# A change to a kernel

A Trainium2 kernel in Tile for eight cores. Each change is traced through the code before it is run; then its result is given, and at the end why.

## The reference

~~~python
import numpy as np
import jax
import jax.numpy as jnp
def _softmax(x, axis=-1):
    return jax.nn.softmax(x, axis=axis)
def _gelu(x):
    return jax.nn.gelu(x, approximate=True)
def _silu(x):
    return jax.nn.silu(x)
def _sigmoid(x):
    return jax.nn.sigmoid(x)
def _layernorm(x, axis=-1, eps=1e-05):
    m = jnp.mean(x, axis=axis, keepdims=True)
    v = jnp.var(x, axis=axis, keepdims=True)
    return (x - m) / jnp.sqrt(v + eps)
def _scatter_add(tgt, idx, src, axis=0):
    return tgt.at[idx].add(src)
def _segment_sum(src, seg, n):
    return jax.ops.segment_sum(src, seg, n)
kernel_name = 'mk_sandwich_d1_jaxref_r4_6669b2'
def setup_float32(seed: int=0):
    np.random.seed(seed)
    _w = jnp.asarray
    def _L0_attn_setup():
        import math
        import jax, jax.numpy as jnp
        import numpy as np
        B, S, D, H, DH = (2, 512, 256, 16, 64)
        INNER = H * DH
        def _l2norm(t):
            n = jnp.linalg.norm(t, axis=-1, keepdims=True)
            return t / jnp.maximum(n, 1e-12)
        key = jax.random.key(0)
        k0, k1, k2, k3 = jax.random.split(key, 4)
        x = jax.random.normal(k0, (B, S, D), dtype=jnp.float32)
        w_q = jax.random.normal(k1, (D, INNER), dtype=jnp.float32) * 0.02
        w_kv = jax.random.normal(k2, (D, 2 * INNER), dtype=jnp.float32) * 0.02
        w_out = jax.random.normal(k3, (INNER, D), dtype=jnp.float32) * 0.02
        b_out = jnp.zeros((D,), dtype=jnp.float32)
        scale_init = -math.log(math.log2(S ** 2 - S))
        scale = jnp.full((1, H, 1, 1), scale_init, dtype=jnp.float32)
        return {'x': x, 'w_q': w_q, 'w_kv': w_kv, 'w_out': w_out, 'b_out': b_out, 'scale': scale}
    _L0_attn_in = _L0_attn_setup()
    def _L0_ffn_setup():
        import jax, jax.numpy as jnp
        import numpy as np
        D_IN, D_HID = (256, 1024)
        def _ternary(key, shape):
            return jax.random.randint(key, shape, -1, 2).astype(jnp.float32)
        def _tlin(x, w, s):
            return jnp.einsum('bsi,oi->bso', x, w) * s
        key = jax.random.key(0)
        ks = jax.random.split(key, 12)
        inv = lambda fan: 1.0 / np.sqrt(fan).astype(np.float32)
        return {'x': jax.random.normal(ks[0], (4, 512, D_IN), dtype=jnp.float32), 'w1_w': _ternary(ks[1], (D_HID, D_IN)), 'w1_s': jax.random.uniform(ks[2], (D_HID,), dtype=jnp.float32) * inv(D_IN), 'w2_w': _ternary(ks[3], (D_HID, D_IN)), 'w2_s': jax.random.uniform(ks[4], (D_HID,), dtype=jnp.float32) * inv(D_IN), 'h1_w': _ternary(ks[5], (D_HID, D_HID)), 'h1_s': jax.random.uniform(ks[6], (D_HID,), dtype=jnp.float32) * inv(D_HID), 'h2_w': _ternary(ks[7], (D_HID, D_HID)), 'h2_s': jax.random.uniform(ks[8], (D_HID,), dtype=jnp.float32) * inv(D_HID), 'w3_w': _ternary(ks[9], (D_IN, D_HID)), 'w3_s': jax.random.uniform(ks[10], (D_IN,), dtype=jnp.float32) * inv(D_HID)}
    _L0_ffn_in = _L0_ffn_setup()
    _d = {'L0_attn_x': _L0_attn_in['x'], 'L0_attn_w_q': _L0_attn_in['w_q'], 'L0_attn_w_kv': _L0_attn_in['w_kv'], 'L0_attn_w_out': _L0_attn_in['w_out'], 'L0_attn_b_out': _L0_attn_in['b_out'], 'L0_attn_scale': _L0_attn_in['scale'], 'L0_ffn_w1_w': _L0_ffn_in['w1_w'], 'L0_ffn_w1_s': _L0_ffn_in['w1_s'], 'L0_ffn_w2_w': _L0_ffn_in['w2_w'], 'L0_ffn_w2_s': _L0_ffn_in['w2_s'], 'L0_ffn_h1_w': _L0_ffn_in['h1_w'], 'L0_ffn_h1_s': _L0_ffn_in['h1_s'], 'L0_ffn_h2_w': _L0_ffn_in['h2_w'], 'L0_ffn_h2_s': _L0_ffn_in['h2_s'], 'L0_ffn_w3_w': _L0_ffn_in['w3_w'], 'L0_ffn_w3_s': _L0_ffn_in['w3_s']}
    _x0 = _d['L0_attn_x']
    _d['L0_attn_x'] = jax.random.normal(jax.random.fold_in(jax.random.key(0), 1), (8, 512, 256), dtype=_x0.dtype)
    del _x0
    return _d
def reference_float32(L0_attn_x, L0_attn_w_q, L0_attn_w_kv, L0_attn_w_out, L0_attn_b_out, L0_attn_scale, L0_ffn_w1_w, L0_ffn_w1_s, L0_ffn_w2_w, L0_ffn_w2_s, L0_ffn_h1_w, L0_ffn_h1_s, L0_ffn_h2_w, L0_ffn_h2_s, L0_ffn_w3_w, L0_ffn_w3_s):
    def _L0_attn_ref(x, w_q, w_kv, w_out, b_out, scale):
        import math
        import jax, jax.numpy as jnp
        import numpy as np
        B, S, D, H, DH = (2, 512, 256, 16, 64)
        INNER = H * DH
        def _l2norm(t):
            n = jnp.linalg.norm(t, axis=-1, keepdims=True)
            return t / jnp.maximum(n, 1e-12)
        b, s, _ = x.shape
        h = scale.shape[1]
        q = (x @ w_q).reshape(b, s, h, -1).transpose(0, 2, 1, 3)
        kv = x @ w_kv
        k, v = jnp.split(kv, 2, axis=-1)
        k = k.reshape(b, s, h, -1).transpose(0, 2, 1, 3)
        v = v.reshape(b, s, h, -1).transpose(0, 2, 1, 3)
        q = _l2norm(q) * jnp.exp(scale)
        k = _l2norm(k)
        sim = jnp.einsum('bhid,bhjd->bhij', q, k)
        attn = jax.nn.softmax(sim, axis=-1)
        out = jnp.einsum('bhij,bhjd->bhid', attn, v)
        out = out.transpose(0, 2, 1, 3).reshape(b, s, h * out.shape[-1])
        return out @ w_out + b_out
    def _L0_ffn_ref(x, w1_w, w1_s, w2_w, w2_s, h1_w, h1_s, h2_w, h2_s, w3_w, w3_s):
        import jax, jax.numpy as jnp
        import numpy as np
        D_IN, D_HID = (256, 1024)
        def _ternary(key, shape):
            return jax.random.randint(key, shape, -1, 2).astype(jnp.float32)
        def _tlin(x, w, s):
            return jnp.einsum('bsi,oi->bso', x, w) * s
        h = jax.nn.silu(_tlin(x, w1_w, w1_s)) * _tlin(x, w2_w, w2_s)
        h = jax.nn.gelu(_tlin(h, h1_w, h1_s), approximate=False)
        h = jax.nn.gelu(_tlin(h, h2_w, h2_s), approximate=False)
        return _tlin(h, w3_w, w3_s)
    x = L0_attn_x
    x = x + _layernorm(_L0_attn_ref(_layernorm(x, axis=-1), L0_attn_w_q, L0_attn_w_kv, L0_attn_w_out, L0_attn_b_out, L0_attn_scale), axis=-1)
    x = x + _layernorm(_L0_ffn_ref(_layernorm(x, axis=-1), L0_ffn_w1_w, L0_ffn_w1_s, L0_ffn_w2_w, L0_ffn_w2_s, L0_ffn_h1_w, L0_ffn_h1_s, L0_ffn_h2_w, L0_ffn_h2_s, L0_ffn_w3_w, L0_ffn_w3_s), axis=-1)
    return x
_drawn_inputs = setup_float32
def setup_float32(seed=0):
    import zlib
    import numpy as np
    out = dict(_drawn_inputs(seed))
    spreads = {'L0_attn_b_out': (0.0, 0.1), 'L0_attn_scale': (-2.8902151584625244, 0.2)}
    factors = {}
    for name, (base, spread) in spreads.items():
        noise = np.random.default_rng([zlib.crc32(name.encode()), seed]).standard_normal(out[name].shape)
        drawn = base * np.exp(spread * noise) if base else spread * noise
        out[name] = jnp.asarray(drawn.astype(out[name].dtype))
    for name, factor in factors.items():
        out[name] = (out[name] * factor).astype(out[name].dtype)
    return out
def setup_inputs():
    return {k: jnp.asarray(v).astype(jnp.bfloat16) for k, v in setup_float32(0).items()}
def reference(**inputs):
    out = reference_float32(**{k: v.astype(jnp.float32) for k, v in inputs.items()})
    return jax.tree.map(lambda v: v.astype(jnp.bfloat16), out)
~~~

## The kernel

This version passes the check below.

~~~python
import concourse.bass as bass
from concourse import mybir
from concourse.masks import make_identity
AF = mybir.ActivationFunctionType
ALU = mybir.AluOpType
BF = mybir.dt.bfloat16
F32 = mybir.dt.float32
SHARD = ("core_a", "core_b", "hbm")
ALL = [list(range(8))]
PSUM = bass.MemoryType.PSUM
ENG = mybir.EngineType
def input_shard_spec():
    return {
        "L0_attn_x": (SHARD, None, None),
        "L0_ffn_w1_w": (SHARD, None),
        "L0_ffn_w2_w": (SHARD, None),
        "L0_ffn_h1_w": (SHARD, None),
        "L0_ffn_h2_w": (SHARD, None),
        "L0_ffn_w3_w": (None, SHARD),
    }
def kernel(tc, ins, outs):
    nc = tc.nc
    I = {k.replace("L0_", ""): v[tuple(slice(None) for _ in v.shape)] for k, v in ins.items()}
    out = outs[0]
    from contextlib import ExitStack
    with ExitStack() as ctx:
        cst = ctx.enter_context(tc.tile_pool(name="cst", bufs=1))
        x_sb = cst.tile([128, 4, 256], BF, name="x_sb")
        x_d = I["attn_x"][0].rearrange("(t p) d -> p t d", p=128)
        nc.sync.dma_start(out=x_sb[:, 0:2, :], in_=x_d[:, 0:2, :])
        nc.scalar.dma_start(out=x_sb[:, 2:4, :], in_=x_d[:, 2:4, :])
        wq = cst.tile([128, 2, 1024], BF, name="wq")
        wk = cst.tile([128, 2, 1024], BF, name="wk")
        wv = cst.tile([128, 2, 1024], BF, name="wv")
        wq_d = I["attn_w_q"].rearrange("(k p) n -> p k n", p=128)
        wkv_d = I["attn_w_kv"].rearrange("(k p) n -> p k n", p=128)
        nc.sync.dma_start(out=wq[:, :, 0:512], in_=wq_d[:, :, 0:512])
        nc.scalar.dma_start(out=wk[:, :, 0:512], in_=wkv_d[:, :, 0:512])
        nc.sync.dma_start(out=wv[:, :, 0:512], in_=wkv_d[:, :, 1024:1536])
        nc.sync.dma_start(out=wq[:, :, 512:1024], in_=wq_d[:, :, 512:1024])
        nc.sync.dma_start(out=wk[:, :, 512:1024], in_=wkv_d[:, :, 512:1024])
        nc.sync.dma_start(out=wv[:, :, 512:1024], in_=wkv_d[:, :, 1536:2048])
        raw12 = cst.tile([128, 512], BF, name="raw12")
        rawh1 = cst.tile([128, 1024], BF, name="rawh1")
        rawh2 = cst.tile([128, 1024], BF, name="rawh2")
        raw3 = cst.tile([128, 2, 128], BF, name="raw3")
        nc.sync.dma_start(out=raw12[:, 0:256], in_=I["ffn_w1_w"])
        nc.sync.dma_start(out=raw12[:, 256:512], in_=I["ffn_w2_w"])
        nc.sync.dma_start(out=rawh1[:], in_=I["ffn_h1_w"])
        nc.sync.dma_start(out=rawh2[:], in_=I["ffn_h2_w"])
        nc.sync.dma_start(out=raw3[:], in_=I["ffn_w3_w"].rearrange("(a p) i -> p a i", p=128))
        wo = cst.tile([128, 8, 256], BF, name="wo")
        nc.sync.dma_start(out=wo[:], in_=I["attn_w_out"].rearrange("(k p) n -> p k n", p=128))
        ident = cst.tile([128, 128], BF, name="ident")
        make_identity(nc, ident[:])
        scl = cst.tile([128, 16], BF, name="scl")
        nc.gpsimd.dma_start(out=scl[:], in_=I["attn_scale"].rearrange("a h b c -> (a b c) h").to_broadcast([128, 16]))
        srow = cst.tile([34, 128], BF, name="srow")
        for n, nm in enumerate(("w1_s", "w2_s", "h1_s", "h2_s")):
            nc.sync.dma_start(out=srow[n * 8:n * 8 + 8, :], in_=I["ffn_" + nm].rearrange("(a p) -> a p", p=128))
        nc.sync.dma_start(out=srow[32:34, :], in_=I["ffn_w3_s"].rearrange("(a p) -> a p", p=128))
        bo = cst.tile([128, 256], BF, name="bo")
        nc.gpsimd.memset(bo[:], 0.0)
        nc.sync.dma_start(out=bo[0:1, :], in_=I["attn_b_out"].rearrange("(a n) -> a n", a=1))
        warm = cst.tile([128, 512], BF, name="warm")
        nc.vector.memset(warm[:], 0.0)
        ones1 = cst.tile([128, 128], BF, name="ones1")
        nc.vector.memset(ones1[:], 1.0)
        sel2 = cst.tile([128, 2], BF, name="sel2")
        nc.vector.memset(sel2[:], 0.0)
        nc.vector.memset(sel2[0:64, 0:1], 1.0)
        nc.vector.memset(sel2[64:128, 1:2], 1.0)
        nhalf = cst.tile([128, 4], F32, name="nhalf")
        nc.vector.memset(nhalf[:], -0.5)
        rbs = [cst.tile([128, 4, 128], BF, name=f"rb{i}") for i in range(2)]
        for t in rbs:
            nc.gpsimd.memset(t[:], 0.0)
        V = cst.tile([128, 4, 16, 65], BF, name="V")
        nc.gpsimd.memset(V[:, :, :, 64:65], 1.0)
        selT = cst.tile([128, 4, 128], BF, name="selT")
        G1 = cst.tile([128, 8, 512], BF, name="G1")
        G2 = cst.tile([128, 8, 1024], BF, name="G2")
        G3 = cst.tile([128, 8, 1280], BF, name="G3")
        loc1 = cst.tile([128, 512], BF, name="loc1")
        loc2 = cst.tile([128, 1024], BF, name="loc2")
        loc3 = cst.tile([128, 1280], BF, name="loc3")
        ev = [cst.tile([128, 8, 256], BF, name=f"ev{t}") for t in range(4)]
        ev.append(cst.tile([64, 8, 256], BF, name="ev4"))
        scol = cst.tile([128, 34], F32, name="scol")
        hs1 = cst.tile([128, 8], F32, name="hs1")
        s12 = cst.tile([128, 8], F32, name="s12")
        qk = ctx.enter_context(tc.tile_pool(name="qk", bufs=1))
        wrk = ctx.enter_context(tc.tile_pool(name="wrk", bufs=2))
        sml = ctx.enter_context(tc.tile_pool(name="sml", bufs=4))
        ps = ctx.enter_context(tc.tile_pool(name="ps", bufs=2, space=PSUM))
        evd = nc.dram_tensor("evd", [128, 8, 1024], BF)
        cc = ctx.enter_context(tc.collective(replica_groups=ALL, shared_outs=[G1[:], G2[:], G3[:]] + [e[:] for e in ev] + [evd[:]], sems=9))
        ctx.enter_context(tc.manual_schedule(engines={ENG.PE, ENG.Activation, ENG.DVE, ENG.Pool}))
        nc.scalar.preload_act_table_set("natural_log_exp_and_others")
        def pj(shape, dt, name):
            return ps.tile(shape, dt, name=name, tag="pj", bufs=3)
        def allgather(i, dst, src):
            cc.remote_dma_broadcast_einops(dst[:], src, remote_sem=cc.sems[i], repeat="R p f -> S p R f")
            cc.wait_inc(cc.sems[i], 16, acquire=[dst[:]])
        OT = qk.tile([128, 8, 512], BF, name="OT")
        qh = qk.tile([128, 8, 512], BF, name="qh")
        kh = qk.tile([128, 8, 512], BF, name="kh")
        wps = ps.tile([128, 512], F32, name="wps", tag="O", bufs=1)
        def warmup(n):
            for _ in range(n):
                nc.tensor.matmul(wps[:], lhsT=ones1[:], rhs=warm[:], start=True, stop=True)
        warmup(7)
        xnT = cst.tile([128, 2, 512], BF, name="xnT")
        raws, sqs, rTs, pts = {}, {}, {}, {}
        def Amm(g, i, tag="pj", lo=0, n=512):
            pp, a = i // 2, i % 2
            w = wk if a else wq
            p = 2 * g + pp
            if (a, p) not in pts:
                pts[a, p] = ps.tile([128, 512], F32, name="pt", tag=tag, bufs=3 if tag == "pj" else 2)
            pt = pts[a, p]
            for k in range(2):
                nc.tensor.matmul(pt[:, lo:lo + n], lhsT=w[:, k, p * 128:(p + 1) * 128], rhs=xnT[:, k, lo:lo + n], start=(k == 0), stop=(k == 1))
        def Aev(g, i):
            pp, a = i // 2, i % 2
            p = 2 * g + pp
            pt = pts.pop((a, p))
            raw = wrk.tile([128, 512], BF, name="raw", bufs=8)
            if g >= 1 and i == 3:
                nc.vector.tensor_copy(out=raw[:], in_=pt[:])
            else:
                nc.scalar.copy(raw[:], pt[:])
            raws[a, p] = raw
            sq = wrk.tile([128, 512], BF, name="sq", bufs=5)
            eng = nc.gpsimd if g >= 1 and i in (0, 1) else nc.vector
            eng.tensor_tensor(out=sq[:], in0=raw[:], in1=raw[:], op=ALU.mult)
            sqs[a, p] = sq
        def A(g, i, tag="pj"):
            Amm(g, i, tag)
            Aev(g, i)
        mv = cst.tile([128, 4, 2], F32, name="mv")
        xn = cst.tile([128, 4, 256], BF, name="xn")
        for c in range(2):
            sts = [sml.tile([128, 6], F32, name="st") for _ in range(2)]
            for t in range(2):
                nc.vector.bn_stats(out=sts[t][:], in_=x_sb[:, 2 * c + t, :])
            for t in range(2):
                nc.vector.bn_aggr(out=mv[:, 2 * c + t, :], in_=sts[t][:])
            for t in (2 * c, 2 * c + 1):
                nc.vector.tensor_scalar(out=xn[:, t, :], in0=x_sb[:, t, :], scalar1=mv[:, t, 0:1], scalar2=None, op0=ALU.subtract)
            tp = pj([128, 2, 256], BF, "tpx")
            for t in range(2):
                for k in range(2):
                    nc.tensor.transpose(tp[:, k, t * 128:(t + 1) * 128], xn[:, 2 * c + t, k * 128:(k + 1) * 128], ident[:])
            nc.scalar.copy(xnT[:, :, c * 256:(c + 1) * 256], tp[:])
            if c == 0:
                Amm(0, 0, "S", 0, 256)
                Amm(0, 1, "S", 0, 256)
        var = cst.tile([128, 4, 1], F32, name="var")
        nc.vector.tensor_scalar(out=var[:], in0=mv[:, :, 1:2], scalar1=1e-5, scalar2=None, op0=ALU.add)
        irs2 = cst.tile([128, 4, 1], F32, name="irs2")
        nc.vector.reciprocal(out=irs2[:], in_=var[:])
        rs = cst.tile([128, 4, 1], F32, name="rs")
        nc.scalar.activation(rs[:], var[:], AF.Ln)
        nc.scalar.activation(rs[:], rs[:], AF.Exp, scale=-0.5)
        rsk = cst.tile([128, 4, 1], F32, name="rsk")
        nc.vector.tensor_scalar(out=rsk[:], in0=rs[:], scalar1=1024.0, scalar2=None, op0=ALU.mult)
        for b in range(4):
            nc.vector.tensor_copy(out=selT[:, b, :].rearrange("p (h d) -> p h d", d=64), in_=ident[:, 2 * b:2 * b + 2].unsqueeze(2).to_broadcast([128, 2, 64]))
        esc = cst.tile([128, 16], F32, name="esc")
        rse = cst.tile([128, 4, 16], F32, name="rse")
        def Bss(g):
            ss = pj([128, 4, 8], F32, "ss")
            for pp in range(2):
                for a in range(2):
                    c = a * 4 + pp * 2
                    for t in range(4):
                        nc.tensor.matmul(ss[:, t, c:c + 2], lhsT=sqs[a, 2 * g + pp][:, t * 128:(t + 1) * 128], rhs=sel2[:], start=True, stop=True)
            sm = sml.tile([128, 4, 8], F32, name="sm")
            nc.vector.tensor_tensor(out=sm[:], in0=ss[:], in1=irs2[:].to_broadcast([128, 4, 8]), op=ALU.mult)
            nc.vector.tensor_scalar(out=sm[:], in0=sm[:], scalar1=1e-24, scalar2=None, op0=ALU.max)
            sms[g] = sm
        sms = {}
        def Brs(g):
            sm = sms.pop(g)
            nc.scalar.activation(sm[:], sm[:], AF.Ln, scale=float(2 ** 20))
            r = sml.tile([128, 4, 8], F32, name="r")
            nc.scalar.activation(r[:], sm[:], AF.Exp, scale=-0.5)
            rb = rbs[g % 2]
            nc.vector.tensor_tensor(out=rb[:, :, 0:4], in0=r[:, :, 0:4], in1=rse[:, :, g * 4:(g + 1) * 4], op=ALU.mult)
            nc.vector.tensor_tensor(out=rb[:, :, 4:8], in0=r[:, :, 4:8], in1=rsk[:].to_broadcast([128, 4, 4]), op=ALU.mult)
        def Btr(g):
            rb = rbs[g % 2]
            tr = pj([128, 512], BF, "tr")
            for t in range(4):
                nc.tensor.transpose(tr[:, t * 128:(t + 1) * 128], rb[:, t, :], ident[:])
            rT = wrk.tile([128, 512], BF, name="rT", bufs=2)
            nc.vector.tensor_copy(out=rT[:], in_=tr[:])
            rTs[g] = rT
        def C(g, pp):
            for a, dst in ((0, qh), (1, kh)):
                p = 2 * g + pp
                bc = pj([128, 512], F32, "bc")
                nc.tensor.matmul(bc[:], lhsT=selT[:, a * 2 + pp, :], rhs=rTs[g][:], start=True, stop=True)
                nc.vector.tensor_tensor(out=dst[:, p, :], in0=bc[:], in1=raws[a, p][:], op=ALU.mult)
        vts = {}
        def vmm(hh, t, tag="pj"):
            pt = ps.tile([128, 512], F32, name="pt", tag=tag, bufs=3 if tag == "pj" else 2)
            for k in range(2):
                nc.tensor.matmul(pt[:], lhsT=xnT[:, k, t * 128:(t + 1) * 128], rhs=wv[:, k, hh * 512:(hh + 1) * 512], start=(k == 0), stop=(k == 1))
            vts[hh, t] = pt
        def vev(hh, t):
            dst = V[:, t, hh * 8:(hh + 1) * 8, 0:64]
            src = vts.pop((hh, t))[:].rearrange("p (h d) -> p h d", d=64)
            if hh == 1 or t == 2:
                nc.vector.tensor_scalar(out=dst, in0=src, scalar1=rs[:, t, :], scalar2=None, op0=ALU.mult)
            else:
                nc.scalar.mul(dst, src, rs[:, t, :])
        def vproj(hh, t):
            vmm(hh, t)
            vev(hh, t)
        UN = [(0, 0), (0, 1), (1, 0), (0, 2), (0, 3), (1, 1), (0, 4), (0, 5), (1, 2), (0, 6), (0, 7), (1, 3), (1, 4), (1, 5), (1, 6), (1, 7)]
        PTs, osbs = {}, {}
        def S(n, jj):
            c, p = UN[n]
            if jj == 0:
                PTs[n] = wrk.tile([128, 2, 2, 2, 256], BF, name="PT", bufs=3)
            s = ps.tile([128, 2, 2, 256], F32, name="S", tag="S", bufs=2)
            for j in range(2):
                for hh in range(2):
                    sl = slice(hh * 64, hh * 64 + 64)
                    jt = jj * 2 + j
                    nc.tensor.matmul(s[:, hh, j, :], lhsT=kh[sl, p, jt * 128:(jt + 1) * 128], rhs=qh[sl, p, c * 256:(c + 1) * 256], start=True, stop=True)
            nc.scalar.activation(PTs[n][:, jj], s[:], AF.Exp, scale=30.0)
        def AV(n, tag="O"):
            c, p = UN[n]
            PT = PTs.pop(n)
            osb = wrk.tile([128, 2, 128], BF, name="osb")
            O = ps.tile([128, 2, 2, 65], F32, name="O", tag=tag, bufs=1 if tag == "O" else 3)
            for hh in range(2):
                for t in range(2):
                    for j in range(4):
                        nc.tensor.matmul(O[:, hh, t, :], lhsT=PT[:, j // 2, hh, j % 2, t * 128:(t + 1) * 128], rhs=V[:, j, 2 * p + hh, :], start=(j == 0), stop=(j == 3))
            ri = sml.tile([128, 2, 2, 1], F32, name="ri")
            nc.vector.reciprocal(out=ri[:], in_=O[:, :, :, 64:65])
            nc.vector.tensor_tensor(out=osb[:].rearrange("p t (h d) -> p h t d", d=64), in0=O[:, :, :, 0:64], in1=ri[:].to_broadcast([128, 2, 2, 64]), op=ALU.mult)
            osbs[n] = osb
        def TO(n):
            c, p = UN[n]
            osb = osbs.pop(n)
            tp = pj([128, 256], BF, "tpo")
            for t in range(2):
                nc.tensor.transpose(tp[:, t * 128:(t + 1) * 128], osb[:, t, :], ident[:])
            nc.vector.tensor_copy(out=OT[:, p, c * 256:(c + 1) * 256], in_=tp[:])
        def tblocks(dst, blocks):
            tw = pj([128, 1024], BF, "tw")
            n = len(blocks)
            for b, src in enumerate(blocks):
                nc.tensor.transpose(tw[:, b * 128:(b + 1) * 128], src, ident[:])
            nc.vector.tensor_copy(out=dst, in_=tw[:, 0:n * 128])
        def scales():
            ts = pj([128, 34], BF, "ts")
            nc.tensor.transpose(ts[:], srow[:], ident[0:34, 0:34])
            nc.vector.tensor_copy(out=scol[:], in_=ts[:])
            nc.vector.tensor_scalar(out=hs1[:], in0=scol[:, 0:8], scalar1=0.5, scalar2=None, op0=ALU.mult)
            nc.vector.tensor_tensor(out=s12[:], in0=hs1[:], in1=scol[:, 8:16], op=ALU.mult)
            for a in range(2):
                nc.vector.tensor_scalar(out=raw3[:, a, :], in0=raw3[:, a, :], scalar1=scol[:, 32 + a:33 + a], scalar2=None, op0=ALU.mult)
        def W(i):
            if i == 0:
                tblocks(loc1[:], [raw12[:, b * 128:(b + 1) * 128] for b in range(4)])
                allgather(0, G1, loc1[:])
            elif i == 1 or i == 2:
                o = (i - 1) * 512
                tblocks(loc2[:, o:o + 512], [rawh1[:, o + b * 128:o + (b + 1) * 128] for b in range(4)])
                if i == 2:
                    allgather(1, G2, loc2[:])
            elif i == 3:
                tblocks(loc3[:, 0:512], [rawh2[:, b * 128:(b + 1) * 128] for b in range(4)])
            elif i == 4:
                tblocks(loc3[:, 512:1024], [rawh2[:, b * 128:(b + 1) * 128] for b in range(4, 8)])
                tblocks(loc3[:, 1024:1280], [raw3[:, a, :] for a in range(2)])
                allgather(2, G3, loc3[:])
        x2 = cst.tile([128, 4, 256], F32, name="x2")
        xb = cst.tile([128, 4, 256], F32, name="xb")
        xn2T = cst.tile([128, 2, 512], BF, name="xn2T")
        def stats2(srcs, n=2):
            m = sml.tile([128, n, 2], F32, name=f"m{n}")
            sts = [sml.tile([128, 6], F32, name="st") for _ in range(n)]
            for i in range(n):
                nc.vector.bn_stats(out=sts[i][:], in_=srcs[i])
            for i in range(n):
                nc.vector.bn_aggr(out=m[:, i, :], in_=sts[i][:])
            r = sml.tile([128, n, 1], F32, name=f"rst{n}")
            nc.vector.tensor_scalar(out=r[:], in0=m[:, :, 1:2], scalar1=1e-5, scalar2=None, op0=ALU.add)
            nc.gpsimd.tensor_tensor(out=r[:], in0=r[:], in1=nhalf[:, 0:n].unsqueeze(2), op=ALU.pow)
            return m, r
        ys, L = {}, {}
        def OP(c, t):
            if t == 0:
                ys[c] = pj([128, 2, 256], F32, "y")
            y = ys[c]
            for p in range(8):
                nc.tensor.matmul(y[:, t, :], lhsT=OT[:, p, c * 256 + t * 128:c * 256 + (t + 1) * 128], rhs=wo[:, p, :], start=(p == 0), stop=False)
            nc.tensor.matmul(y[:, t, :], lhsT=ones1[:], rhs=bo[:], start=False, stop=True)
        def LN(c, step):
            y = ys[c]
            T = 2 * c
            if step == 0:
                L[c] = stats2([y[:, 0, :], y[:, 1, :]])
            elif step == 1:
                m, r = L[c]
                for t in range(2):
                    nc.vector.scalar_tensor_tensor(out=x2[:, T + t, :], in0=y[:, t, :], scalar=r[:, t, :], in1=x_sb[:, T + t, :], op0=ALU.mult, op1=ALU.add)
                mr = sml.tile([128, 2, 1], F32, name="mr")
                nc.vector.tensor_tensor(out=mr[:], in0=m[:, :, 0:1], in1=r[:], op=ALU.mult)
                m2, r2 = stats2([x2[:, T, :], x2[:, T + 1, :]])
                L[c] = (mr, m2, r2)
            elif step == 2:
                mr, m2, r2 = L[c]
                nb = sml.tile([128, 2, 1], F32, name="nb")
                nc.vector.scalar_tensor_tensor(out=nb[:], in0=m2[:, :, 0:1], scalar=-1.0, in1=r2[:], op0=ALU.mult, op1=ALU.mult)
                xn2 = wrk.tile([128, 2, 256], BF, name="xn2")
                if c == 1:
                    nc.scalar.activation(xn2[:, 0, :], x2[:, T, :], AF.Identity, scale=r2[:, 0, :], bias=nb[:, 0, :])
                for t in range(c, 2):
                    nc.vector.tensor_scalar(out=xn2[:, t, :], in0=x2[:, T + t, :], scalar1=r2[:, t, :], scalar2=nb[:, t, :], op0=ALU.mult, op1=ALU.add)
                for t in range(2):
                    nc.gpsimd.tensor_tensor(out=xb[:, T + t, :], in0=x2[:, T + t, :], in1=mr[:, t, :].to_broadcast([128, 256]), op=ALU.subtract)
                L[c] = xn2
            else:
                xn2 = L[c]
                tp = pj([128, 2, 256], BF, "tp2")
                for t in range(2):
                    for k in range(2):
                        nc.tensor.transpose(tp[:, k, t * 128:(t + 1) * 128], xn2[:, t, k * 128:(k + 1) * 128], ident[:])
                nc.scalar.copy(xn2T[:, :, c * 256:(c + 1) * 256], tp[:])
        h = [[[cst.tile([128, 256], BF, name=f"h{l}_{c}_{m}") for m in range(8)] for c in range(2)] for l in range(2)]
        h.append(h[0])
        def w12(c, m):
            cs = slice(c * 256, (c + 1) * 256)
            if m % 2 == 0:
                z = ps.tile([128, 2, 256], F32, name="zz", tag="S", bufs=2)
            else:
                z = pj([128, 2, 256], F32, "zz")
            z1, z2 = z[:, 0, :], z[:, 1, :]
            for k in range(2):
                nc.tensor.matmul(z1, lhsT=G1[:, m, k * 128:(k + 1) * 128], rhs=xn2T[:, k, cs], start=(k == 0), stop=(k == 1))
            for k in range(2):
                nc.tensor.matmul(z2, lhsT=G1[:, m, 256 + k * 128:256 + (k + 1) * 128], rhs=xn2T[:, k, cs], start=(k == 0), stop=(k == 1))
            th = wrk.tile([128, 256], F32, name="th", bufs=3)
            nc.scalar.activation(th[:], z1, AF.Tanh, scale=hs1[:, m:m + 1])
            if m % 2 == 0:
                u = wrk.tile([128, 256], F32, name="u", bufs=3)
                nc.vector.scalar_tensor_tensor(out=u[:], in0=th[:], scalar=1.0, in1=z1, op0=ALU.add, op1=ALU.mult)
                nc.vector.scalar_tensor_tensor(out=h[0][c][m][:], in0=z2, scalar=s12[:, m:m + 1], in1=u[:], op0=ALU.mult, op1=ALU.mult)
            else:
                z2s = wrk.tile([128, 256], BF, name="z2s", bufs=2)
                nc.scalar.mul(z2s[:], z2, s12[:, m:m + 1])
                ub = wrk.tile([128, 256], BF, name="ub", bufs=2)
                nc.vector.scalar_tensor_tensor(out=ub[:], in0=th[:], scalar=1.0, in1=z1, op0=ALU.add, op1=ALU.mult)
                nc.vector.tensor_tensor(out=h[0][c][m][:], in0=z2s[:], in1=ub[:], op=ALU.mult)
        def hid(l, c, ms, lo=0, n=256):
            G = G2 if l == 1 else G3
            ms = list(ms)
            zs = {}
            def mm(m, ks):
                if m not in zs:
                    zs[m] = pj([128, n], F32, "z")
                for k in ks:
                    nc.tensor.matmul(zs[m][:], lhsT=G[:, m, k * 128:(k + 1) * 128], rhs=h[l - 1][c][k][:, lo:lo + n], start=(k == 0), stop=(k == 7))
            for m in ms:
                if m == 0 and len(ms) > 1:
                    mm(0, range(7))
                    mm(1, range(7))
                    mm(0, [7])
                elif m == 1 and 0 in ms:
                    mm(1, [7])
                else:
                    mm(m, range(8))
                col = 8 + l * 8 + m
                nc.scalar.activation(h[l][c][m][:, lo:lo + n], zs[m][:], AF.Gelu, scale=scol[:, col:col + 1])
        fin = cst.tile([128, 4, 256], BF, name="fin")
        yy = {}
        TILES = [(0, 128), (128, 128), (256, 128), (384, 64), (448, 64)]
        def w3(i):
            lo, n = TILES[i]
            t, o = lo // 128, lo % 128
            yy[i] = ps.tile([128, 256], F32, name="y3", tag="S", bufs=2)
            for k in range(8):
                nc.tensor.matmul(yy[i][o:o + n, :], lhsT=h[2][t // 2][k][:, lo % 256:lo % 256 + n], rhs=G3[:, k, 1024:1280], start=(k == 0), stop=(k == 7))
        def fin_ln(i):
            lo, n = TILES[i]
            t, o = lo // 128, lo % 128
            P = slice(o, o + n)
            y = yy[i][P, :]
            st = sml.tile([128, 6], F32, name="st")
            nc.vector.bn_stats(out=st[P], in_=y)
            m = sml.tile([128, 2], F32, name="m1")
            nc.vector.bn_aggr(out=m[P], in_=st[P])
            r = sml.tile([128, 1], F32, name="rst1")
            nc.vector.tensor_scalar(out=r[P], in0=m[P, 1:2], scalar1=1e-5, scalar2=None, op0=ALU.add)
            nc.gpsimd.tensor_tensor(out=r[P], in0=r[P], in1=nhalf[P, 0:1], op=ALU.pow)
            tmp = wrk.tile([128, 256], F32, name="tmp")
            nc.vector.tensor_scalar(out=tmp[P], in0=y, scalar1=m[P, 0:1], scalar2=None, op0=ALU.subtract)
            nc.vector.scalar_tensor_tensor(out=fin[P, t, :], in0=tmp[P], scalar=r[P], in1=xb[P, t, :], op0=ALU.mult, op1=ALU.add)
        def send(i):
            lo, n = TILES[i]
            t, o = lo // 128, lo % 128
            P = slice(o, o + n)
            e = ev[i][0:n]
            cc.remote_dma_broadcast_einops(e, fin[P, t, :], remote_sem=cc.sems[3 + i], repeat="R p f -> S p R f")
            cc.wait_inc(cc.sems[3 + i], 16, acquire=[e])
            nc.sync.dma_start(out=out[:, lo:lo + n, :].rearrange("r p d -> p r d"), in_=e)
        flag = cst.tile([1, 1], mybir.dt.int32, name="flag")
        regs = {}
        def unsafe_flag():
            mx = sml.tile([1, 1], F32, name="mx")
            nc.vector.tensor_reduce(out=mx[:], in_=scl[0:1, :], axis=mybir.AxisListType.X, op=ALU.max)
            nc.vector.tensor_scalar(out=flag[:], in0=mx[:], scalar1=-100.0, scalar2=None, op0=ALU.is_gt)
        def load_flag():
            regs["unsafe"] = nc.values_load(flag[0:1, 0:1], min_val=0, max_val=1)
        def max_attention():
            with tc.For_i(0, 8, 1) as i:
                p = bass.ds(i, 1)
                osf = wrk.tile([128, 4, 128], BF, name="osf", tag="raw", bufs=8)
                qc = wrk.tile([128, 512], BF, name="qc", tag="raw", bufs=8)
                nc.vector.tensor_copy(out=qc[:], in_=qh[:, p, :].rearrange("d o i -> d (o i)"))
                kc = wrk.tile([128, 512], BF, name="kc", tag="raw", bufs=8)
                nc.vector.tensor_copy(out=kc[:], in_=kh[:, p, :].rearrange("d o i -> d (o i)"))
                vc = wrk.tile([128, 4, 2, 65], BF, name="vc", bufs=1)
                nc.vector.tensor_copy(out=vc[:], in_=V[:, :, bass.ds(2 * i, 2), :])
                for hh in range(2):
                    sl = slice(hh * 64, hh * 64 + 64)
                    for it in range(4):
                        isl = slice(it * 128, (it + 1) * 128)
                        s = ps.tile([128, 512], F32, name="Sf", tag="S", bufs=2)
                        nc.tensor.matmul(s[:], lhsT=qc[sl, isl], rhs=kc[sl, :], start=True, stop=True)
                        nm = sml.tile([128, 1], F32, name="nm")
                        nc.vector.tensor_reduce(out=nm[:], in_=s[:], axis=mybir.AxisListType.X, op=ALU.max, negate=True)
                        P = wrk.tile([128, 512], BF, name="Pf", tag="raw", bufs=8)
                        nc.scalar.activation(P[:], s[:], AF.Exp, bias=nm[:])
                        tp = pj([128, 512], BF, "tpf")
                        for j in range(4):
                            nc.tensor.transpose(tp[:, j * 128:(j + 1) * 128], P[:, j * 128:(j + 1) * 128], ident[:])
                        PT = wrk.tile([128, 4, 128], BF, name="PTf", tag="sq", bufs=5)
                        nc.vector.tensor_copy(out=PT[:].rearrange("p a b -> p (a b)"), in_=tp[:])
                        O = ps.tile([128, 65], F32, name="Of", tag="O", bufs=1)
                        for j in range(4):
                            nc.tensor.matmul(O[:], lhsT=PT[:, j, :], rhs=vc[:, j, hh, :], start=(j == 0), stop=(j == 3))
                        ri = sml.tile([128, 1], F32, name="rif")
                        nc.vector.reciprocal(out=ri[:], in_=O[:, 64:65])
                        nc.vector.tensor_scalar(out=osf[:, it, sl], in0=O[:, 0:64], scalar1=ri[:], scalar2=None, op0=ALU.mult)
                tp = pj([128, 512], BF, "tpf")
                for it in range(4):
                    nc.tensor.transpose(tp[:, it * 128:(it + 1) * 128], osf[:, it, :], ident[:])
                nc.vector.tensor_copy(out=OT[:, p, :].rearrange("d o i -> d (o i)"), in_=tp[:])
        Amm(0, 0, "S", 256, 256)
        Aev(0, 0)
        Amm(0, 1, "S", 256, 256)
        Aev(0, 1)
        A(0, 2)
        A(0, 3)
        vmm(0, 0, "S")
        vmm(0, 1, "S")
        nc.scalar.activation(esc[:], scl[:], AF.Exp)
        nc.vector.tensor_tensor(out=rse[:], in0=rsk[:].to_broadcast([128, 4, 16]), in1=esc[:].unsqueeze(1).to_broadcast([128, 4, 16]), op=ALU.mult)
        Bss(0)
        Brs(0)
        unsafe_flag()
        vev(0, 0)
        A(1, 0)
        vev(0, 1)
        A(1, 1)
        Btr(0)
        Amm(1, 2)
        C(0, 0)
        Aev(1, 2)
        fill = {
            0: [lambda: C(0, 1), lambda: A(1, 3), lambda: vproj(0, 2)],
            1: [lambda: vproj(0, 3), lambda: Bss(1), lambda: Brs(1)],
            2: [lambda: A(2, 0)],
            3: [lambda: Btr(1), lambda: vproj(1, 0)],
            4: [lambda: C(1, 0), lambda: A(2, 1)],
            5: [lambda: C(1, 1), lambda: A(2, 2)],
            7: [lambda: Bss(2), lambda: Brs(2), lambda: vproj(1, 1)],
            8: [lambda: A(3, 0)],
            9: [lambda: Btr(2), lambda: vproj(1, 2)],
            10: [lambda: C(2, 0), lambda: A(3, 1)],
            11: [lambda: C(2, 1), lambda: A(3, 2)],
            12: [lambda: A(3, 3)],
            13: [lambda: Bss(3), lambda: Brs(3), lambda: vproj(1, 3)],
            6: [lambda: A(2, 3), load_flag],
            14: [lambda: nc.scalar.preload_act_table_set("exp_and_others"), scales],
            15: [lambda: Btr(3)],
            16: [lambda: C(3, 0)],
            17: [lambda: C(3, 1)],
            19: [lambda: W(0)],
            20: [lambda: W(1)],
            21: [lambda: W(2)],
            22: [lambda: W(3)],
            23: [lambda: W(4)],
            24: [lambda: TO(10), lambda: OP(0, 0)],
            25: [lambda: OP(0, 1)],
            26: [lambda: LN(0, 0)],
            28: [lambda: LN(0, 1)],
            30: [lambda: LN(0, 2)],
            31: [lambda: LN(0, 3)],
        }
        for n in range(16):
            S(n, 0)
            if n < 0:
                S(n, 1)
            for f in fill.get(2 * n, ()):
                f()
            if n >= 0:
                S(n, 1)
            if n >= 2 and n != 12:
                TO(n - 2)
            if n >= 1:
                AV(n - 1)
            for f in fill.get(2 * n + 1, ()):
                f()
        AV(15, "pj")
        TO(14)
        w12(0, 0)
        w12(0, 1)
        TO(15)
        w12(0, 2)
        w12(0, 3)
        w12(0, 4)
        nc.scalar.preload_act_table_set("gelu_and_others")
        OP(1, 0)
        w12(0, 5)
        w12(0, 6)
        w12(0, 7)
        OP(1, 1)
        LN(1, 0)
        LN(1, 1)
        hid(1, 0, range(0, 3))
        LN(1, 2)
        hid(1, 0, range(3, 6))
        LN(1, 3)
        hid(1, 0, range(6, 8))
        w12(1, 0)
        for m in range(1, 8):
            w12(1, m)
            hid(2, 0, [m - 1])
        hid(2, 0, [7])
        hid(1, 1, [0, 1], 0, 128)
        w3(0)
        w3(1)
        fin_ln(0)
        send(0)
        fin_ln(1)
        send(1)
        hid(1, 1, range(2, 8), 0, 128)
        hid(2, 1, range(8), 0, 128)
        hid(1, 1, [0, 1], 128, 128)
        w3(2)
        fin_ln(2)
        send(2)
        hid(1, 1, range(2, 8), 128, 128)
        hid(2, 1, range(8), 128, 64)
        hid(2, 1, [0, 1], 192, 64)
        w3(3)
        fin_ln(3)
        send(3)
        hid(2, 1, range(2, 8), 192, 64)
        w3(4)
        fin_ln(4)
        send(4)
        with tc.If(regs["unsafe"] > 0):
            max_attention()
            for c in range(2):
                OP(c, 0)
                OP(c, 1)
                for step in range(4):
                    LN(c, step)
                for m in range(8):
                    w12(c, m)
                hid(1, c, range(8))
                hid(2, c, range(8))
            for i in range(5):
                w3(i)
                fin_ln(i)
            cc.remote_dma_broadcast_einops(evd[:], fin[:].rearrange("p t d -> p (t d)"), remote_sem=cc.sems[8], repeat="R p f -> S p R f")
            cc.wait_inc(cc.sems[8], 16, acquire=[evd[:]])
            for t in range(4):
                nc.sync.dma_start(out=out[:, t * 128:(t + 1) * 128, :].rearrange("r p d -> p r d"), in_=evd[:, :, t * 256:(t + 1) * 256])
~~~

## The check

Each version is built for the chip and then run in the instruction-level simulator with its race detector on. The run must end, and the outputs must be finite and agree with the reference within bounds. A version can fail by a data race, a semaphore race, a deadlock, NaN or inf, wrong values, a read of memory that it has not written, or a refusal by the build. The simulator fills memory that was never written with NaN and refuses most reads of bytes that still belong to an earlier tile. Tile gives a tile its slot at its first write; tiles of one tag take their slots in the order in which the code first writes them, while other ready work may be reordered; a deadlock over slots is found when the kernel is built.

## Change 1, to the kernel above

~~~diff
--- before.py
+++ after.py
@@ -220,8 +220,8 @@
             vmm(hh, t)
             vev(hh, t)
         UN = [(0, 0), (0, 1), (1, 0), (0, 2), (0, 3), (1, 1), (0, 4), (0, 5), (1, 2), (0, 6), (0, 7), (1, 3), (1, 4), (1, 5), (1, 6), (1, 7)]
-        PTs, osbs = {}, {}
-        def S(n, jj):
+        PTs, osbs, Ss = {}, {}, {}
+        def Smm(n, jj):
             c, p = UN[n]
             if jj == 0:
                 PTs[n] = wrk.tile([128, 2, 2, 2, 256], BF, name="PT", bufs=3)
@@ -231,7 +231,9 @@
                     sl = slice(hh * 64, hh * 64 + 64)
                     jt = jj * 2 + j
                     nc.tensor.matmul(s[:, hh, j, :], lhsT=kh[sl, p, jt * 128:(jt + 1) * 128], rhs=qh[sl, p, c * 256:(c + 1) * 256], start=True, stop=True)
-            nc.scalar.activation(PTs[n][:, jj], s[:], AF.Exp, scale=30.0)
+            Ss[n, jj] = s
+        def Sexp(n, jj):
+            nc.scalar.activation(PTs[n][:, jj], Ss.pop((n, jj))[:], AF.Exp)
         def AV(n, tag="O"):
             c, p = UN[n]
             PT = PTs.pop(n)
@@ -417,7 +419,7 @@
         def unsafe_flag():
             mx = sml.tile([1, 1], F32, name="mx")
             nc.vector.tensor_reduce(out=mx[:], in_=scl[0:1, :], axis=mybir.AxisListType.X, op=ALU.max)
-            nc.vector.tensor_scalar(out=flag[:], in0=mx[:], scalar1=-100.0, scalar2=None, op0=ALU.is_gt)
+            nc.vector.tensor_scalar(out=flag[:], in0=mx[:], scalar1=4.0, scalar2=None, op0=ALU.is_gt)
         def load_flag():
             regs["unsafe"] = nc.values_load(flag[0:1, 0:1], min_val=0, max_val=1)
         def max_attention():
@@ -508,13 +510,15 @@
             31: [lambda: LN(0, 3)],
         }
         for n in range(16):
-            S(n, 0)
-            if n < 0:
-                S(n, 1)
+            Smm(n, 0)
+            if n < 11:
+                Smm(n, 1)
+            Sexp(n, 0)
             for f in fill.get(2 * n, ()):
                 f()
-            if n >= 0:
-                S(n, 1)
+            if n >= 11:
+                Smm(n, 1)
+            Sexp(n, 1)
             if n >= 2 and n != 12:
                 TO(n - 2)
             if n >= 1:
~~~

### Trace

**Step 1, the hunks.**
- Hunk 1: `S(n, jj)` becomes `Smm(n, jj)`. It makes `PTs[n]` (tag `PT`, bufs=3) and one PSUM tile of tag `S` (bufs=2, two banks each), and runs four matmuls.
- Hunk 2: the tile is kept in `Ss[n, jj]`. `Sexp(n, jj)` pops it and runs Exp into `PTs[n][:, jj]`, with `scale=30.0` gone.
- Hunk 3: the flag constant goes from -100.0 to 4.0. This touches `flag`, and through it the `tc.If` that holds `max_attention()`, the second FFN and `cc.sems[8]`.
- Hunk 4: for n < 11 both score halves are issued before the first Exp and the fills. For n >= 11 the second half stays after the fills.

**Step 2, what the flag now decides.** `scl` holds `attn_scale`, drawn as -2.89 times a positive factor, so every entry is negative. The old test, max > -100, gave 1, so the fallback ran and rewrote all of `out`. The new test, max > 4, gives 0 and the body is skipped. The outputs are then those of the five `send(i)` calls, so the straight path must be right on its own, including the parts the fallback used to hide.

**Step 3, is Exp with scale 1 right?** `Brs` computes r = exp(-0.5 ln(2^20 sm)) = 1/(1024 sqrt(sm)). `sm` is the sum of squares of the raw projection times `irs2` = 1/(var + eps), which is the squared norm of the true q or k. For q, `rse = rsk*esc` = 1024·rs·exp(scale), so `rb` is rs·exp(scale)/norm. For k it is rs/norm. `C` multiplies these into `raws`, so qh·kh is already the reference's `sim`. A factor of 30 was the wrong one; 1 is correct, and `max_attention` likewise uses Exp with no scale. Values are bounded by exp(scale), about 0.06 here and 54.6 at the threshold, so Exp without a max subtraction stays finite. The default-scale form is legal: ScalarE reads PSUM and writes bf16 to SBUF.

**Step 4, are the names and layouts consistent?** `Ss[n, jj] = s` precedes each `Ss.pop((n, jj))`: for n=0, both keys are set and then popped; for n=15, (15,1) is set after the fills and popped next. No remaining line calls `S(`. The tile `[128, 2, 2, 256]` matches `PTs[n][:, jj]`, ordered hh then j. `AV` reads `PT[:, j // 2, hh, j % 2, ...]`, the same order.

**Step 5, can moving `Smm(n, 1)` ahead of fill 2n read unwritten `qh` or `kh`?** It reads column p of both, as `Smm(n, 0)` does, and `C(g, pp)` writes all 512 columns of p at once.
- p=0: `C(0, 0)` runs before the loop. p=1: fill 0, used at n=1.
- p=2: `C(1, 0)` in fill 4 (n=2), used at n=3. p=3: fill 5, used at n=4.
- p=4: fill 10 (n=5), used at n=6. p=5: fill 11, used at n=7.
- p=6: fill 16 (n=8), used at n=9. p=7: fill 17, used at n=10.

Every column exists before `Smm(n, 0)`, so the early second half is covered as well.

**Step 6, can the two `S` slots deadlock?** Before the loop, `vmm(0, 0, "S")` and `vmm(0, 1, "S")` hold both; `vev(0, 0)` and `vev(0, 1)` read them before the loop.
- n=0: `Smm(0,0)` takes slot 0, `Smm(0,1)` slot 1; neither needs `Sexp(0,0)`.
- n=1: `Smm(1,0)` needs `Sexp(0,0)`, `Smm(1,1)` needs `Sexp(0,1)`. Both stand earlier on ScalarE, and the fill 0 work ahead of `Sexp(0,1)` depends on PE work issued before `Smm(1,0)`.
- n=10 to 11: `Smm(11,0)` needs `Sexp(10,0)`; `Smm(11,1)` follows fill 22 and needs `Sexp(10,1)`.
- n=15: `w12(0, 0)` afterwards needs `Sexp(15,0)`.

No fill uses tag `S`; the PSUM tiles that fills take are all `pj`, whose first-write order is unchanged. Every wait points backward in program order, so no cycle forms.

**Step 7, do banks collide?** `S` takes 2×2 banks, `pj` 3 and `O` 1: eight, as before. While `Sexp(n,0)` reads one pair, `Smm(n,1)` writes the other. The Trainium skill's PSUM page warns that two row tiles writing one bank at once collide. Here hh=0 (rows 0-63) writes `s[:, 0]`, 2 KiB, one bank; hh=1 writes the other bank. Back-to-back calls use different slots, and a slot is reused only after its Exp. Each matmul is its own start/stop group, so clearing bits on the neighbouring half drops no accumulation.

**Step 8, `PT` slots.** The first write is now in `Sexp(n, 0)`, still in order n. `PT` n needs `AV(n-3)`, written in iteration n-2. It closes there.

**Step 9, does the straight path complete attention?** `TO(n-2)` covers 0 to 13 except 10; fill 24 holds `TO(10)`, then `OP(0, 0)`. By then all (0, p) units, n = 0,1,3,4,6,7,9,10, are in `OT`. `TO(14)` and `TO(15)` precede `OP(1, 0)`. `V` for p >= 4 is finished in fill 13, before `AV(6)` at n=7.

**Step 10, is the sliced FFN right, given that h[2] is h[0]?** `hid(2, 0, ...)` overwrites `h[0][0]` only after `hid(1, 0, ...)` has read it. `hid(2, 1, range(8), 0, 128)` overwrites columns 0:128 of `h[0][1]`; `hid(1, 1, ..., 128, 128)` afterwards reads columns 128:256, untouched. `hid(2, 1, ..., 128, 64)` and `192, 64` come after all of those. `w3(3)` reads columns 128:192 and `w3(4)` 192:256, written to partitions 64:128 and sent through `ev4` of 64 partitions. The tiles cover rows 0, 128, 256, 384 and 448, all 512. Formulas are those of the fallback.

**Step 11, does skipping the body leave a wait unmet?** The increment through `cc.sems[8]` and its `wait_inc` are both inside the `If`. `attn_scale` is not sharded, so all cores skip together. Sems 0 to 7 have their waits outside. How the collective handles ready signals for the unused `evd` is not in the printed lines; nothing printed waits on it outside the body.

**Step 12, forecast.** No fault was followed to an end. The riskiest new access is the early `Smm(n, 1)`, on slot and operands; it is closed by its wait for `Sexp(n-1, 1)`, which stands earlier in the code, on ScalarE, and by `C` writing whole columns before `Smm(n, 0)`. The residual risk is the untaken `If`. The version is expected to pass.

Verdict before the run: it passes the check (chance of passing: 91 in 100).

### Result

The version passed the check.

## Why change 1 passed

A near version gave wrong values:

~~~text
AssertionError: relative error 2.951762e-02 > 2e-2
assert 0.029517624116689338 < 0.02
~~~

From that version to this one:

~~~diff
--- before.py
+++ after.py
@@ -221,6 +221,6 @@
             vev(hh, t)
         UN = [(0, 0), (0, 1), (1, 0), (0, 2), (0, 3), (1, 1), (0, 4), (0, 5), (1, 2), (0, 6), (0, 7), (1, 3), (1, 4), (1, 5), (1, 6), (1, 7)]
-        PTs, osbs = {}, {}
-        def S(n, jj):
+        PTs, osbs, Ss = {}, {}, {}
+        def Smm(n, jj):
             c, p = UN[n]
             if jj == 0:
@@ -232,5 +232,7 @@
                     jt = jj * 2 + j
                     nc.tensor.matmul(s[:, hh, j, :], lhsT=kh[sl, p, jt * 128:(jt + 1) * 128], rhs=qh[sl, p, c * 256:(c + 1) * 256], start=True, stop=True)
-            nc.scalar.activation(PTs[n][:, jj], s[:], AF.Exp, scale=30.0)
+            Ss[n, jj] = s
+        def Sexp(n, jj):
+            nc.scalar.activation(PTs[n][:, jj], Ss.pop((n, jj))[:], AF.Exp)
         def AV(n, tag="O"):
             c, p = UN[n]
@@ -418,5 +420,5 @@
             mx = sml.tile([1, 1], F32, name="mx")
             nc.vector.tensor_reduce(out=mx[:], in_=scl[0:1, :], axis=mybir.AxisListType.X, op=ALU.max)
-            nc.vector.tensor_scalar(out=flag[:], in0=mx[:], scalar1=-100.0, scalar2=None, op0=ALU.is_gt)
+            nc.vector.tensor_scalar(out=flag[:], in0=mx[:], scalar1=4.0, scalar2=None, op0=ALU.is_gt)
         def load_flag():
             regs["unsafe"] = nc.values_load(flag[0:1, 0:1], min_val=0, max_val=1)
@@ -509,11 +511,13 @@
         }
         for n in range(16):
-            S(n, 0)
-            if n < 0:
-                S(n, 1)
+            Smm(n, 0)
+            if n < 11:
+                Smm(n, 1)
+            Sexp(n, 0)
             for f in fill.get(2 * n, ()):
                 f()
-            if n >= 0:
-                S(n, 1)
+            if n >= 11:
+                Smm(n, 1)
+            Sexp(n, 1)
             if n >= 2 and n != 12:
                 TO(n - 2)
@@ -571,5 +575,5 @@
         fin_ln(4)
         send(4)
-        with tc.If(regs["unsafe"] > 5):
+        with tc.If(regs["unsafe"] > 0):
             max_attention()
             for c in range(2):
~~~

The version holds because the straight path is now correct alone. `Brs` and `C` already put the norms and exp(scale) into `qh` and `kh`, so their product is the reference's `sim`. `AF.Exp` without a scale is the right softmax numerator. All `attn_scale` entries are negative, so `scalar1=4.0` gives flag 0 and the `If` body, with its max-subtracting attention, is skipped.

The near version shows what the Exp line prevents. There the Exp has `scale=30.0`, and the flag is 1 because of `scalar1=-100.0`. But `is_gt` yields 0 or 1, and `load_flag` declares `max_val=1`, so `regs["unsafe"] > 5` cannot be true. The fallback never rewrites `out`, and scores thirty times too large reach it: at the base scale the bound exp(-2.89), about 0.056, becomes about 1.67. The message fits: relative error 2.951762e-02 against 2e-2, with no race or NaN.

The passing kernel before change 1 had the same factor 30. It was protected by `> 0` with the -100.0 test, which ran the fallback and overwrote everything. The rule comes from the code and the reference. That the factor alone gives this exact error was not run separately.

On a chip. No chip run of this version is shown, and a pass in the simulator leaves that open.

The trace in hindsight. The forecast was right, for the right cause. Steps 2 and 3 decided it: the fallback no longer runs for these inputs, and the factor 30 was the wrong one. The recount agrees on `C` before each column's first use, two banks times two `S` slots plus three plus one, and `AV(n-3)` in iteration n-2. One number is loose: step 3's bound of about 0.06 holds at the base scale of -2.89, while the drawn entries spread around it, so a head whose entry is nearer zero has a larger bound, still below 1. The conclusion of step 3 stands.

Step 11 rested partly on what the printed lines do not show, how the collective handles the unused `evd`. The pass settles that doubt for this run. The settled rules agree: here the `wait_inc` inside the arm executes nothing and itself holds no engine, and the join makes up the skipped body's count. The taken fallback remains not run in this version.

To carry over. When a change alters the condition of a fallback that rewrites the whole output, evaluate the flag for the test's inputs and check every constant of the path that then supplies the result, here the scale of the Exp against what the operands already contain.
